# A change to a kernel

A Trainium2 kernel in raw Bass. Each change is traced through the code before it is run; then its result is given, and at the end why.

## The inputs

From the reference program:

~~~python
kernel_name = 'mk_hybrid_d1_jaxref_r8_484a71'
~~~

The reference program's inputs, by name, type and shape:

~~~text
L0_attn_a_x: float32 [4, 256, 512]
L0_attn_a_w_attn: float32 [1536, 512]
L0_attn_a_w_proj: float32 [512, 512]
L0_attn_a_adapter_wte: float32 [10, 512]
L0_attn_a_gating: float32 [1]
L0_attn_b_in_proj_w: float32 [18560, 512]
L0_attn_b_conv_w: float32 [10240, 1, 4]
L0_attn_b_conv_b: float32 [10240]
L0_attn_b_dt_bias: float32 [128]
L0_attn_b_A_log: float32 [128]
L0_attn_b_D: float32 [128]
L0_attn_b_norm_w: float32 [8192]
L0_attn_b_out_w: float32 [512, 8192]
L0_ffn_weight: float32 [512, 512]
L0_ffn_bias: float32 [512]
L0_ffn_centroids: float32 [64, 512]
L0_ffn_assignments: int32 [512]
~~~

## The kernel

This version passes the check below. Parts that the changes do not touch are left out, as marked.

~~~python
from contextlib import ExitStack
import numpy as np
import concourse.bass as bass
from concourse import mybir
F32 = mybir.dt.float32
F32R = mybir.dt.float32r
BF16 = mybir.dt.bfloat16
I32 = mybir.dt.int32
ALU = mybir.AluOpType
ACT = mybir.ActivationFunctionType
AX = mybir.AxisListType
P = 128
B, T, C = 4, 256, 512
ROWS = B * T
NT = ROWS // P
KT = C // P
EPS = 1e-5
MASKED = -1e30
HEADS, HD = 32, 16
SLOT = 32
HG = HEADS // 4
NPRE = 10
PG = 4
NCL = 64
THRESHOLD = 0.01
TEMPERATURE = 0.1
MH, MP, MN, MG, MK = 128, 64, 128, 8, 4
PAIRS = MH // 2 // MG
NXT = MH * MP // P
GHEADS = MH // MG
BLK = 3 * P
GS = MH * MP // MG
def at_least(engine, semaphore, value):
    if isinstance(value, int) and value <= 0:
        return
    engine.wait_ge(semaphore, value)
def layernorm_stats(nc, dve, x, t, stats, mv, s, base):
    dve.bn_stats(stats[:, t, :], x[:, t, :]).then_inc(s["stat"], 1)
    dve.wait_ge(s["stat"], 2 * (base + t) + 1)
    dve.bn_aggr(mv[:, t, :], stats[:, t, :]).then_inc(s["stat"], 1)
def layernorm_rstd(pool, t, mv, mhalf, s, base):
    pool.wait_ge(s["stat"], 2 * (base + t + 1))
# ... lines 43 to 48 stand in the diff
    ln = Shared()
    n = NT if full else 2
    ln.n = n
    ln.stats = ctx.enter_context(nc.sbuf_tensor(tag + "_stats", [P, NT, 6], F32))
    ln.mv = ctx.enter_context(nc.sbuf_tensor(tag + "_mv", [P, NT, 2], F32))
    ln.xn = ctx.enter_context(nc.sbuf_tensor(tag + "_xn", [P, 2, C], F32))
# ... lines 55 to 70 stand in the diff
        for k in range(KT):
            last = pe.transpose(sh.ps[:, ln.bank0 + t % 2, k * P:(k + 1) * P],
                                ln.xn[:, t % 2, k * P:(k + 1) * P], sh.ident[:, :])
        last.then_inc(ln.s["turned"], 1)
    def place(t):
        return slice((t % ln.n) * P, (t % ln.n + 1) * P)
    def psum(t):
        return sh.ps[:, ln.bank0 + t % 2, :].rearrange("p (k c) -> p k c", k=KT)
    def hi_act(act, t):
        act.wait_ge(ln.s["turned"], t + 1)
        act.copy(ln.hi[:, :, place(t)], psum(t)).then_inc(ln.s["hi"], 1)
    def lo_dve(dve, t):
# ... lines 83 to 89 stand in the diff
    for k in range(tiles):
        (lh, ll), (rh, rl) = lhs(k), rhs(k)
        pe.matmul(out, lh, rh, start=(k == 0), stop=False)
        pe.matmul(out, lh, rl, start=False, stop=False)
        last = pe.matmul(out, ll, rh, start=False, stop=(k == tiles - 1))
    return last
def setup(nc, sh, block, x_in):
    made, xin = sh.sem("setup_made"), sh.x_arrived
    @block.sync
    def _(sp):
        for t in range(NT):
            sp.dma_start(sh.x[:, t, :], x_in[t * P:(t + 1) * P, :]).then_inc(xin[t], 16)
    @block.gpsimd
    def _(pool):
        pool.memset(sh.mhalf[:, :], -0.5).then_inc(made, 1)
        pool.memset(sh.ident[:, :], 0.0).then_inc(made, 1)
        pool.memset(sh.zeros[:, :], 0.0).then_inc(made, 1)
        pool.wait_ge(made, 3)
        pool.affine_select(out=sh.ident[:, :], in_=sh.ident[:, :], compare_op=ALU.not_equal, fill=1.0,
                           base=0, pattern=[[-1, P]], channel_multiplier=1).then_inc(made, 1)
        pool.affine_select(out=sh.mask_qk[:, :], in_=sh.zeros[:, :], compare_op=ALU.is_ge, fill=MASKED,
                           base=0, pattern=[[-1, P]], channel_multiplier=1).then_inc(made, 1)
        pool.affine_select(out=sh.mask_kq[:, :], in_=sh.zeros[:, :], compare_op=ALU.is_ge, fill=MASKED,
                           base=0, pattern=[[1, P]], channel_multiplier=-1).then_inc(made, 1)
        pool.wait_ge(made, 4)
        pool.tensor_copy(sh.ident16[:, :], sh.ident[:, :]).then_inc(made, 1)
        pool.wait_ge(made, 7)
def build_attention(nc, sh, ins):
    with ExitStack() as ctx:
        def sb(name, shape, dt=F32):
            return ctx.enter_context(nc.sbuf_tensor("att_" + name, shape, dt))
        sem = lambda name: sh.sem("att_" + name)
        ps, x = sh.ps, sh.x
        q_rows = sb("q_rows", [P, NT, HEADS, SLOT])
        kT = sb("kT", [P, HG, ROWS])
        v = sb("v", [P, NT, HEADS, SLOT])
        a_bd = sb("a_bd", [P, HG, 4 * NPRE])
        av_bd = sb("av_bd", [8 * NPRE, PG, 8, HD])
        gate = sb("gate", [P, 1])
        made, misc = sem("made"), sem("misc_in")
        inner = ExitStack()
        def isb(name, shape, dt=F32):
            return inner.enter_context(nc.sbuf_tensor("att_" + name, shape, dt))
        with inner:
            ln = build_layernorm(nc, sh, inner, "ln1", 6, False)
            NRAW = 2
            wq_raw = isb("w_raw", [P, NRAW, C])
            wq_hi, wq_lo = isb("w_hi", [P, 3, KT, C], F32R), isb("w_lo", [P, 3, KT, C], F32R)
            cos, sin = isb("cos", [P, 2, HD]), isb("sin", [P, 2, HD])
            k_rows = isb("k_rows", [P, 2, HEADS, SLOT])
            rot = isb("rot", [P, 2, HEADS, HD])
            pre_raw = isb("pre_raw", [P, KT, P])
            pre_hi, pre_lo = isb("pre_hi", [P, KT, P], F32R), isb("pre_lo", [P, KT, P], F32R)
            ak_rows = isb("ak_rows", [NPRE, HEADS, SLOT])
            av_rows = isb("av_rows", [NPRE, HEADS, HD])
            w_in = [sem(f"w_in{i}") for i in range(NRAW)]
            w_hi_done, w_lo_done = sem("w_hi_done"), sem("w_lo_done")
            pre_done = sem("pre_done")
            proj, rope1, rope2, v_done = sem("proj"), sem("rope1"), sem("rope2"), sem("v_done")
            k_turned, k_out = sem("k_turned"), sem("k_out")
            ad, ad_rows, ad_turned, ad_k, ad_v = (sem("ad"), sem("ad_rows"), sem("ad_turned"), sem("ad_k"),
                                                  sem("ad_v"))
            block = inner.enter_context(nc.Block())
            chunks = [(c, k) for c in range(3) for k in range(KT)]
            @block.sync
            def _(sp):
                for n, (c, k) in enumerate(chunks):
                    at_least(sp, w_lo_done, n - NRAW + 1)
                    sp.dma_start(wq_raw[:, n % NRAW, :], ins["w_attn_T"][k * P:(k + 1) * P, c * C:(c + 1) * C])\
                      .then_inc(w_in[n % NRAW], 16)
                sp.wait_ge(made, 7)
                sp.wait_ge(ad_rows, 2)
                for s in range(8):
                    sp.dma_start(av_bd[s * NPRE:(s + 1) * NPRE, :, s, :],
                                 av_rows[:, s:HEADS:8, :]).then_inc(ad_v, 16)
                sp.wait_ge(ad_v, 8 * 16)
            @block.gpsimd
            def _(pool):
                pool.memset(pre_raw[:, :, :], 0.0).then_inc(made, 1)
                pool.memset(q_rows[:, :, :, HD:SLOT], 0.0).then_inc(made, 1)
                pool.memset(k_rows[:, :, :, HD:SLOT], 0.0).then_inc(made, 1)
                pool.memset(v[:, :, :, HD:SLOT], 0.0).then_inc(made, 1)
                pool.memset(ak_rows[:, :, :], 0.0).then_inc(made, 1)
                pool.memset(a_bd[:, :, :], 0.0).then_inc(made, 1)
                pool.memset(av_bd[:, :, :, :], 0.0).then_inc(made, 1)
# ... lines 175 to 183 stand in the diff
                for t in range(2, NT):
                    ln.rstd_pool(pool, t)
                pool.wait_ge(misc, 16 * 4)
                pool.tensor_copy(pre_hi[:, :, :], pre_raw[:, :, :]).then_inc(pre_done, 1)
                pool.wait_ge(pre_done, 1)
                pool.tensor_tensor(pre_lo[:, :, :], pre_raw[:, :, :], pre_hi[:, :, :].bitcast(F32),
                                   ALU.subtract).then_inc(pre_done, 1)
            @block.scalar
            def _(act):
                act.dma_start(cos[:, :, :], ins["cos"]).then_inc(misc, 16)
                act.dma_start(sin[:, :, :], ins["sin"]).then_inc(misc, 16)
                act.wait_ge(made, 1)
                act.dma_start(pre_raw[:, :, 0:NPRE], ins["prefix_T"]).then_inc(misc, 16)
                act.dma_start(gate[:, :], ins["gating"].partition_broadcast(P)).then_inc(misc, 16)
                def split_hi(n):
                    c, k = chunks[n]
                    act.wait_ge(w_in[n % NRAW], 16 * (n // NRAW + 1))
                    act.copy(wq_hi[:, c, k, :], wq_raw[:, n % NRAW, :]).then_inc(w_hi_done, 1)
                def v_out(t):
                    act.wait_ge(proj, 3 * t + 3)
                    act.copy(v[:, t, :, 0:HD], ps[:, (3 * t + 2) % 4, :].rearrange("p (h d) -> p h d", d=HD))\
                       .then_inc(v_done, 1)
                def k_turn_out(t):
                    for half in range(2):
# ... lines 208 to 216 stand in the diff
                for t in range(NT):
# ... lines 218 to 223 stand in the diff
                k_turn_out(NT - 1)
                act.wait_ge(ad, 2)
                act.copy(ak_rows[:, :, 0:HD], ps[0:NPRE, 0, :].rearrange("p (h d) -> p h d", d=HD))\
                   .then_inc(ad_rows, 1)
                act.copy(av_rows[:, :, :], ps[0:NPRE, 1, :].rearrange("p (h d) -> p h d", d=HD))\
                   .then_inc(ad_rows, 1)
                act.wait_ge(ad_turned, 1)
                for s in range(4):
                    act.copy(a_bd[32 * s:32 * s + 32, :, s * NPRE:(s + 1) * NPRE],
                             ps[32 * s:32 * s + 32, 2, 0:HG * NPRE].rearrange("p (g a) -> p g a", a=NPRE))\
                       .then_inc(ad_k, 1)
            @block.vector
            def _(dve):
                def rope(t, which, out):
                    n = 2 * t + which
                    bank = (3 * t + which) % 4
                    src = ps[:, bank, :].rearrange("p (h d) -> p h d", d=HD)
                    co = cos[:, t % 2, :].unsqueeze(1).broadcast_to([P, HEADS, HD])
                    sn = sin[:, t % 2, :].unsqueeze(1).broadcast_to([P, HEADS, HD])
                    dve.wait_ge(proj, 3 * t + which + 1)
                    sc = 0.25 if which == 0 else 1.0
                    dve.scalar_tensor_tensor(out=rot[:, which, :, 0:HD // 2], in0=src[:, :, HD // 2:HD], scalar=-sc,
                                             in1=sn[:, :, 0:HD // 2], op0=ALU.mult, op1=ALU.mult)
                    dve.scalar_tensor_tensor(out=rot[:, which, :, HD // 2:HD], in0=src[:, :, 0:HD // 2], scalar=sc,
                                             in1=sn[:, :, HD // 2:HD], op0=ALU.mult, op1=ALU.mult)
                    dve.scalar_tensor_tensor(out=out, in0=src, scalar=sc, in1=co, op0=ALU.mult, op1=ALU.mult)\
# ... lines 250 to 268 stand in the diff
                    rope(t, 1, k_rows[:, t % 2, :, 0:HD])
            @block.tensor
            def _(pe):
                def project(t):
                    for c in range(3):
                        n = 3 * t + c
                        if t == 0:
                            pe.wait_ge(w_lo_done, KT * (c + 1))
                        if n >= 4:
                            ot, oc = (n - 4) // 3, (n - 4) % 3
                            if oc == 2:
                                pe.wait_ge(v_done, ot + 1)
                            else:
                                pe.wait_ge(rope1, 2 * ot + oc + 1)
                        if c == 0:
                            pe.wait_ge(ln.s["lo"], t + 1)
                        three_pass(pe, ps[:, n % 4, :],
                                   lambda k: (ln.hi[:, k, ln.place(t)], ln.lo[:, k, ln.place(t)]),
                                   lambda k: (wq_hi[:, c, k, :], wq_lo[:, c, k, :])).then_inc(proj, 1)
                def turn_k(t):
                    pe.wait_ge(rope2, 2 * t + 2)
                    for half in range(2):
                        at_least(pe, k_out, 2 * (t - 1) + half + 1)
                        for g in range(4):
                            hg = 4 * half + g
                            last = pe.transpose(ps[:, 4 + half, g * P:(g + 1) * P],
                                                k_rows[:, t % 2, 4 * hg:4 * hg + 4, :], sh.ident[:, :])
                        last.then_inc(k_turned, 1)
                ln.turn_pe(pe, 0)
                for t in range(NT):
                    if t + 1 < NT:
                        ln.turn_pe(pe, t + 1)
                    project(t)
                    if t:
                        turn_k(t - 1)
                turn_k(NT - 1)
                pe.wait_ge(pre_done, 2)
                pe.wait_ge(rope2, 2 * NT)
                pe.wait_ge(v_done, NT)
                for c in range(2):
                    three_pass(pe, ps[:, c, :], lambda k: (pre_hi[:, k, :], pre_lo[:, k, :]),
# ... lines 310 to 326 left out
        with ExitStack() as inner:
# ... lines 328 to 333 left out
            def _(act):
                for n in range(4 * B):
                    b = n // 4
                    if n % 4 == 0:
                        at_least(act, scored, HG * HALVES * (b - 1))
# ... lines 339 to 343 left out
            def _(dve):
# ... lines 345 to 352 left out
            def _(pe):
                def turn_batch(b):
                    for n in range(4 * b, 4 * b + 4):
                        at_least(pe, q_out, n - 1)
                        turn_q(pe, n // 2, n % 2, ps[:, 6 + n % 2, :]).then_inc(q_turned, 1)
                turn_batch(0)
                for u, (b, hg, half) in enumerate(units):
# ... lines 360 to 362 left out
                    at_least(pe, maxed, u - 2)
# ... lines 364 to 424 left out
        def _(sp):
            for k in range(KT):
                at_least(sp, wp_lo, k - 1)
                sp.dma_start(w_raw[:, k % 2, :], ins["w_proj_T"][k * P:(k + 1) * P, :]).then_inc(wp_in[k], 16)
        @block.gpsimd
        def _(pool):
            for k in range(KT):
# ... lines 432 to 434 left out
                pool.tensor_tensor(w_lo[:, k, :], w_raw[:, k % 2, :], w_hi[:, k, :].bitcast(F32), ALU.subtract)\
                    .then_inc(wp_lo, 1)
        @block.scalar
        def _(act):
            for i in range(n_steps):
                if i < NI:
                    act.wait_ge(scored2, i + 1)
                    at_least(act, pv, i - 1)
                    act.activation(probs[:, i % 2, :, :], ps[:, 0:4, 0:BLK], ACT.Exp).then_inc(exped, 1)
                for stage, t in side.get(i, []):
                    if stage == "a_scores":
                        act.wait_ge(aux_free, first_use[(stage, t)] + 1)
                        act.activation(ea[:, t % 2, :, :], ea[:, t % 2, :, :], ACT.Exp,
                                       scale=4.0 / float(np.sqrt(np.float32(C)))).then_inc(a_exp, 1)
        @block.vector
        def _(dve):
            def bank(n):
                return ps[:, 6 + n % 2, :]
            def run(stage, t):
# ... lines 454 to 459 left out
                elif stage == "a_scores":
# ... lines 461 to 463 left out
                    dve.tensor_tensor(ea[:, t % 2, :, :], sc,
                                      am[:, t % 2, :].unsqueeze(2).broadcast_to([P, HEADS, NPRE]),
                                      ALU.subtract).then_inc(aux_free, 1)
                elif stage == "a_turn":
# ... lines 468 to 473 left out
                    dve.tensor_scalar(asum[:, t % 2, :], asum[:, t % 2, :], gate[:, 0:1], None, ALU.mult)\
                       .then_inc(a_sum, 1)
                elif stage == "a_values":
                    dve.wait_ge(a_sum, 3 * t + 3)
                    dve.tensor_tensor(ya[:, t % 3, :, :], bank(n).rearrange("p (h d) -> p h d", d=HD),
                                      asum[:, t % 2, :].unsqueeze(2).broadcast_to([P, HEADS, HD]),
                                      ALU.mult).then_inc(aux_free, 1)
                elif stage == "y_turn":
# ... lines 482 to 487 left out
                    for half in range(2):
                        dve.tensor_tensor(y[:, t % 2, hs[half], :], half_of[half][:, :, 0:HD],
                                          rsum[:, t % 2, hs[half]].unsqueeze(2).broadcast_to([P, 16, HD]),
                                          ALU.mult).then_inc(aux_free, 1)
# ... lines 492 to 494 left out
                elif stage == "y_turn2":
# ... lines 496 to 498 left out
                    dve.tensor_tensor(y_lo[:, t % 2, :, :], src, y_hi[:, t % 2, :, :].bitcast(F32), ALU.subtract)\
# ... lines 500 to 512 left out
        def _(pe):
            def scores(i):
# ... lines 515 to 517 left out
                at_least(pe, exped, i)
# ... lines 519 to 529 left out
            def values(i):
                b, hg = i // HG, i % HG
                pe.wait_ge(exped, i + 1)
                at_least(pe, pv_out, i - 1)
# ... lines 534 to 539 left out
            def run(stage, t):
# ... lines 541 to 553 left out
                for part in range(uses[stage]):
                    at_least(pe, aux_free, n + part - 1)
# ... lines 556 to 591 left out
def build_ffn(nc, sh, ins, tag):
    with ExitStack() as ctx:
        def sb(name, shape, dt=F32):
            return ctx.enter_context(nc.sbuf_tensor(f"{tag}_{name}", shape, dt))
        sem = lambda name: sh.sem(f"{tag}_{name}")
        ps, x = sh.ps, sh.x
        ln = build_layernorm(nc, sh, ctx, tag + "_ln", 6, True)
# ... lines 599 to 602 left out
        bias = sb("bias", [P, C])
        assigned, assigned_f = sb("assigned", [NCL, C], I32), sb("assigned_f", [NCL, C])
        cluster_id = sb("cluster_id", [NCL, 1])
        one_hot = sb("one_hot", [NCL, C], BF16)
        logits_T = sb("logits_T", [NCL, ROWS])
        prob = sb("prob", [P, NT, NCL])
        row = sb("row", [P, 4, NT])
        best = sb("best", [P, NCL])
        best_c = sb("best_c", [NCL, 1])
        chosen = sb("chosen", [NCL, P], BF16)
        mask, bias_m = sb("mask", [P, C]), sb("bias_m", [P, C])
        part = sb("part", [P, 2, C])
        w_in, c_in, misc = sem("w_in"), sem("c_in"), sem("misc_in")
        made, w_hi_done, w_lo_done, c_done = sem("made"), sem("w_hi_done"), sem("w_lo_done"), sem("c_done")
        hot, logits, logits_out, turned = sem("hot"), sem("logits"), sem("logits_out"), sem("turned")
        sm, ex, best_T, mask_ps, masked = sem("sm"), sem("exp"), sem("best_T"), sem("mask_ps"), sem("masked")
        dense, dense_read, summed = sem("dense"), sem("dense_read"), sem("summed")
        BANKS = [3, 4, 5, 0, 1]
        block = ctx.enter_context(nc.Block())
        @block.sync
        def _(sp):
            sp.wait_ge(made, 1)
            sp.dma_start(c_raw[:, :, 0:NCL], ins["centroids_T"]).then_inc(c_in, 16)
            sp.dma_start(w_raw[:, :, :], ins["w_ffn_T"].rearrange("(k p) n -> p k n", p=P)).then_inc(w_in, 16)
            sp.dma_start(assigned[:, :], ins["assignments"].partition_broadcast(NCL)).then_inc(misc, 16)
            sp.dma_start(bias[:, :], ins["ffn_bias"].partition_broadcast(P)).then_inc(misc, 16)
        @block.gpsimd
        def _(pool):
            pool.memset(c_raw[:, :, :], 0.0).then_inc(made, 1)
            pool.iota(cluster_id[:, :], pattern=[[0, 1]], base=0, channel_multiplier=1,
                      allow_small_or_imprecise_dtypes=True).then_inc(made, 1)
            for t in range(2):
                ln.rstd_pool(pool, t)
            pool.wait_ge(c_in, 16)
            pool.tensor_copy(c_hi[:, :, :], c_raw[:, :, :]).then_inc(c_done, 1)
            pool.wait_ge(c_done, 1)
            pool.tensor_tensor(c_lo[:, :, :], c_raw[:, :, :], c_hi[:, :, :].bitcast(F32), ALU.subtract)\
                .then_inc(c_done, 1)
            for t in range(2, NT):
                ln.rstd_pool(pool, t)
            for k in range(KT):
                pool.wait_ge(w_hi_done, k + 1)
                pool.tensor_tensor(w_lo[:, k, :], w_raw[:, k, :], w_hi[:, k, :].bitcast(F32), ALU.subtract)\
# ... lines 646 to 652 stand in the diff
                    act.copy(w_hi[:, t - NT + KT, :], w_raw[:, t - NT + KT, :]).then_inc(w_hi_done, 1)
            for half in range(2):
                act.wait_ge(logits, half + 1)
                act.copy(logits_T[:, half * 512:(half + 1) * 512], ps[0:NCL, half, :]).then_inc(logits_out, 1)
            act.wait_ge(sm, 2)
            act.activation(prob[:, :, :], prob[:, :, :], ACT.Exp, scale=1.0 / TEMPERATURE).then_inc(ex, 1)
# ... lines 659 to 671 stand in the diff
            dve.wait_ge(hot, 1)
            dve.tensor_scalar(one_hot[:, :], assigned_f[:, :], cluster_id[:, 0:1], None, ALU.is_equal)\
                .then_inc(hot, 1)
            lg = ps[:, 2, :].rearrange("p (t c) -> p t c", c=NCL)
            def wide(a):
                return a.unsqueeze(2).broadcast_to([P, NT, NCL])
            dve.wait_ge(turned, 1)
            dve.tensor_reduce(row[:, 0, :], lg, AX.X, ALU.max).then_inc(sm, 1)
            dve.wait_ge(sm, 1)
            dve.tensor_tensor(prob[:, :, :], lg, wide(row[:, 0, :]), ALU.subtract).then_inc(sm, 1)
            dve.wait_ge(ex, 1)
            dve.tensor_reduce(row[:, 1, :], prob[:, :, :], AX.X, ALU.add).then_inc(sm, 1)
            dve.wait_ge(sm, 3)
            dve.reciprocal(row[:, 2, :], row[:, 1, :]).then_inc(sm, 1)
            dve.wait_ge(sm, 4)
            dve.tensor_tensor(prob[:, :, :], prob[:, :, :], wide(row[:, 2, :]), ALU.mult).then_inc(sm, 1)
            dve.wait_ge(sm, 5)
            dve.tensor_reduce(best[:, :], prob[:, :, :].rearrange("p t c -> p c t"), AX.X, ALU.max).then_inc(sm, 1)
            dve.tensor_reduce(row[:, 0, :], prob[:, :, :], AX.X, ALU.max).then_inc(sm, 1)
            dve.wait_ge(sm, 7)
            dve.tensor_scalar(row[:, 3, :], row[:, 0, :], THRESHOLD, None, ALU.is_gt).then_inc(sm, 1)
            dve.wait_ge(best_T, 1)
            dve.tensor_reduce(best_c[:, :], ps[0:NCL, 6, 0:P], AX.X, ALU.max).then_inc(sm, 1)
            dve.wait_ge(sm, 9)
            dve.tensor_scalar(chosen[:, :], sh.zeros[0:NCL, :], best_c[:, 0:1], THRESHOLD, ALU.add, ALU.is_gt)\
                .then_inc(sm, 1)
            dve.wait_ge(mask_ps, 1)
            dve.tensor_copy(mask[:, :], ps[:, 7, :]).then_inc(masked, 1)
            dve.wait_ge(masked, 1)
            dve.tensor_tensor(bias_m[:, :], mask[:, :], bias[:, :], ALU.mult).then_inc(masked, 1)
            dve.wait_ge(masked, 2)
            for t in range(NT):
                hit = row[:, 3, t:t + 1]
                dve.wait_ge(dense, t + 1)
                dve.scalar_tensor_tensor(out=part[:, t % 2, :], in0=ps[:, BANKS[t % 5], :], scalar=hit,
                                         in1=mask[:, :], op0=ALU.mult, op1=ALU.mult).then_inc(dense_read, 1)
                dve.scalar_tensor_tensor(out=x[:, t, :], in0=bias_m[:, :], scalar=hit, in1=x[:, t, :],
                                         op0=ALU.mult, op1=ALU.add).then_inc(summed, 1)
                dve.wait_ge(dense_read, t + 1)
                dve.wait_ge(summed, t + 1)
                dve.tensor_tensor(x[:, t, :], x[:, t, :], part[:, t % 2, :], ALU.add)
        @block.tensor
        def _(pe):
            def cluster_logits(half):
                pe.wait_ge(ln.s["lo"], 4 * half + 4)
# ... lines 717 to 719 left out
                three_pass(pe, ps[:, half, :], lambda k: (c_hi[:, k, :], c_lo[:, k, :]),
                           lambda k: (ln.hi[:, k, cols], ln.lo[:, k, cols])).then_inc(logits, 1)
            def dense_rows(t):
# ... lines 723 to 726 left out
                at_least(pe, dense_read, t - 4)
                three_pass(pe, ps[:, BANKS[t % 5], :],
                           lambda k: (ln.hi[:, k, t * P:(t + 1) * P], ln.lo[:, k, t * P:(t + 1) * P]),
# ... lines 730 to 739 left out
            last.then_inc(turned, 1)
# ... lines 741 to 769 left out
def build_mixer(nc, sh, ins):
    with ExitStack() as ctx:
        def sb(name, shape, dt=F32):
            return ctx.enter_context(nc.sbuf_tensor("mix_" + name, shape, dt))
        sem = lambda name: sh.sem("mix_" + name)
# ... lines 775 to 785 left out
        with ExitStack() as inner:
            def isb(name, shape, dt=F32):
                return inner.enter_context(nc.sbuf_tensor("mdt_" + name, shape, dt))
            ln = build_layernorm(nc, sh, inner, "mln", 6, True, (xnT_hi, xnT_lo))
            w_raw, w_hi, w_lo = isb("dt_raw", [P, KT, P]), isb("dt_hi", [P, KT, P], F32R), isb("dt_lo", [P, KT, P], F32R)
            head = isb("head", [MH, 3])
            z, e, s1, w2, pl = (isb(n, [MH, ROWS]) for n in ("z", "e", "s1", "w2", "poly"))
            dt, da, cum, ones = (isb(n, [MH, ROWS]) for n in ("dt", "da", "cum", "ones"))
            parts = isb("parts", [MH, 3, ROWS], BF16)
            made, w_in, c_in, w_done = sem("dt_made"), sem("dt_w_in"), sem("dt_c_in"), sem("dt_w_done")
            proj, step, ex, split, moved = (sem("dt_proj"), sem("dt_step"), sem("dt_exp"), sem("dt_split"),
                                            sem("dt_moved"))
            turned, read = sem("dt_turned"), sem("dt_read")
            block = inner.enter_context(nc.Block())
            @block.sync
            def _(sp):
                sp.dma_start(w_raw[:, :, :].rearrange("p k c -> p (k c)"), w_stream[0, :, :]).then_inc(w_in, 16)
                sp.dma_start(head[:, 0:1], ins["dt_bias"].unsqueeze(1)).then_inc(c_in, 16)
                sp.dma_start(head[:, 1:2], ins["A_log"].unsqueeze(1)).then_inc(c_in, 16)
                sp.dma_start(consts[:, :, :], ins["consts"]).then_inc(c_in, 16)
                sp.dma_start(lead_w[:, :], ins["lead_w"]).then_inc(c_in, 16)
                sp.dma_start(norm_w[:, :, :], ins["norm_w"]).then_inc(c_in, 16)
                sp.wait_ge(c_in, 5 * 16)
                for part in range(3):
                    sp.wait_ge(split, (1, 3, 5)[part])
                    sp.dma_start(cum_parts[part, :, :], parts[:, part, :]).then_inc(moved, 16)
                sp.wait_ge(moved, 3 * 16)
            @block.gpsimd
            def _(pool):
                pool.memset(sel[:, :, :], 0.0).then_inc(made, 1)
                pool.memset(ones[:, :], 1.0).then_inc(made, 1)
                pool.wait_ge(w_in, 16)
                pool.tensor_copy(w_hi[:, :, :], w_raw[:, :, :]).then_inc(w_done, 1)
                pool.wait_ge(w_done, 1)
                pool.tensor_tensor(w_lo[:, :, :], w_raw[:, :, :], w_hi[:, :, :].bitcast(F32), ALU.subtract)\
                    .then_inc(w_done, 1)
                for t in range(NT):
                    ln.rstd_pool(pool, t)
                for part in range(3):
                    pool.wait_ge(made, 2 + part)
                    pool.affine_select(out=sel[:, :, :], in_=sel[:, :, :], compare_op=ALU.not_equal, fill=1.0,
                                       base=-part * GHEADS, pattern=[[-1, GHEADS], [0, P]], channel_multiplier=1)\
# ... lines 828 to 834 stand in the diff
                act.wait_ge(step, 3)
                act.activation(e[:, :], e[:, :], ACT.Exp).then_inc(ex, 1)
# ... lines 837 to 849 stand in the diff
                    instruction.then_inc(step, 1)
                    dve.wait_ge(step, nstep[0])
                dve.wait_ge(c_in, 5 * 16)
                for half in range(2):
                    dve.wait_ge(proj, half + 1)
                    chained(dve.tensor_scalar(z[:, half * 512:(half + 1) * 512], ps[:, half, :], head[:, 0:1], None,
                                              ALU.add))
                chained(dve.scalar_tensor_tensor(out=e[:, :], in0=z[:, :], scalar=-1.0, in1=z[:, :], op0=ALU.mult,
                                                 op1=ALU.min))
                dve.wait_ge(ex, 2)
                chained(dve.tensor_scalar(s1[:, :], e[:, :], 2.0, None, ALU.add))
                chained(dve.reciprocal(s1[:, :], s1[:, :]))
                chained(dve.tensor_tensor(s1[:, :], s1[:, :], e[:, :], ALU.mult))
                chained(dve.tensor_tensor(w2[:, :], s1[:, :], s1[:, :], ALU.mult))
                chained(dve.tensor_scalar(pl[:, :], w2[:, :], 1.0 / 15.0, None, ALU.mult))
                for n in (13, 11, 9, 7, 5, 3):
                    chained(dve.scalar_tensor_tensor(out=pl[:, :], in0=pl[:, :], scalar=1.0 / n, in1=w2[:, :],
                                                     op0=ALU.add, op1=ALU.mult))
                chained(dve.scalar_tensor_tensor(out=pl[:, :], in0=pl[:, :], scalar=1.0, in1=s1[:, :], op0=ALU.add,
                                                 op1=ALU.mult))
                chained(dve.tensor_scalar(z[:, :], z[:, :], 0.0, None, ALU.max))
                chained(dve.scalar_tensor_tensor(out=dt[:, :], in0=pl[:, :], scalar=2.0, in1=z[:, :], op0=ALU.mult,
                                                 op1=ALU.add))
                chained(dve.tensor_scalar(da[:, :], dt[:, :], head[:, 2:3], -1.0, ALU.mult, ALU.mult))
                dve.wait_ge(made, 2)
                for b in range(B):
                    tb = slice(b * T, (b + 1) * T)
                    chained(dve.tensor_tensor_scan(cum[:, tb], ones[:, tb], da[:, tb], 0.0, ALU.mult, ALU.add))
                dve.tensor_copy(parts[:, 0, :], cum[:, :]).then_inc(split, 1)
                dve.wait_ge(split, 1)
                dve.tensor_tensor(e[:, :], cum[:, :], parts[:, 0, :], ALU.subtract).then_inc(split, 1)
                dve.wait_ge(split, 2)
                dve.tensor_copy(parts[:, 1, :], e[:, :]).then_inc(split, 1)
                dve.wait_ge(split, 3)
                dve.tensor_tensor(s1[:, :], e[:, :], parts[:, 1, :], ALU.subtract).then_inc(split, 1)
                dve.wait_ge(split, 4)
                dve.tensor_copy(parts[:, 2, :], s1[:, :]).then_inc(split, 1)
                for n in range(4):
                    dve.wait_ge(turned, n + 1)
                    dst, scale = ((dt_rows, 1.0), (ncum_rows, -1.0))[n // 2]
                    dve.tensor_scalar(dst[:, 4 * (n % 2):4 * (n % 2) + 4, :],
                                      ps[:, 2 + n, :].rearrange("p (t h) -> p t h", h=MH), scale, None, ALU.mult)
            @block.tensor
            def _(pe):
# ... lines 894 to 896 left out
                for half in range(2):
                    pe.wait_ge(ln.s["lo"], 4 * half + 4)
# ... lines 899 to 902 left out
                for n in range(4):
# ... lines 904 to 909 left out
                    last.then_inc(turned, 1)
# ... lines 911 to 929 left out
        rstd = sb("rstd", [P, NT])
# ... lines 931 to 977 left out
        def _(sp):
            def load_w(n, at):
                at_least(sp, w_lo_done, n - RAW)
                sp.dma_start(w_raw[:, at % RAW, :], w_stream[bass.ds(n, 1), :, :]).then_inc(w_arrived[at % RAW], 16)
            def load_wo(g, k):
                at_least(sp, wo_lo_done, PAIRS * g + k - 1)
                sp.dma_start(wo_raw[:, k % 2, :], wo_stream[bass.ds(PAIRS * g + k, 1), :, :])\
                    .then_inc(wo_arrived[k % 2], 16)
            def body(g, first, last):
                at_least(sp, spread, GHEADS * g)
# ... lines 988 to 1001 left out
        def _(pool):
            def split_w(n, at, uses):
# ... lines 1004 to 1008 left out
                pool.tensor_tensor(w_hi[:, at % 2, :, :], raw, one, ALU.mult).then_inc(w_hi_done, 1)
                pool.wait_ge(w_hi_done, n)
                pool.tensor_tensor(w_lo[:, at % 2, :, :], raw, w_hi[:, at % 2, :, :].bitcast(F32),
                                   ALU.subtract).then_inc(w_lo_done, 1)
# ... lines 1013 to 1016 left out
            def wo_low(g, k):
                pool.wait_ge(wo_hi_done, PAIRS * g + k + 1)
                pool.tensor_tensor(wo_lo[:, k % 4, :], wo_raw[:, k % 2, :], wo_hi[:, k % 4, :].bitcast(F32),
                                   ALU.subtract).then_inc(wo_lo_done, 1)
            def gate_pair(g, k):
                pair = PAIRS * g + k
                for half in range(2):
# ... lines 1024 to 1026 left out
                    pool.tensor_tensor(gated[:, k % 2, cols], xT[:, k % 2, cols], gated[:, k % 2, cols], ALU.mult)\
                        .then_inc(y_gated, 1)
                for half in range(2):
                    cols = slice(half * 512, (half + 1) * 512)
                    pool.wait_ge(g_hi_done, 2 * pair + half + 1)
                    pool.tensor_tensor(g_lo[:, k % 4, cols], gated[:, k % 2, cols],
                                       g_hi[:, k % 4, cols].bitcast(F32), ALU.subtract).then_inc(g_lo_done, 1)
# ... lines 1034 to 1037 left out
            def group_rstd(g, at):
                pool.wait_ge(aux_free, at)
                pool.tensor_tensor(rstd[:, :], rstd[:, :], sh.mhalf[:, 0:1].broadcast_to([P, NT]), ALU.pow)\
# ... lines 1041 to 1067 left out
        def _(act):
            def tap0(n_prod, dst, w, bias, half):
                act.wait_ge(projected, 2 * (n_prod - 1) + half + 1)
                act.activation(dst[:, half * 512:(half + 1) * 512], ps[:, half, :], ACT.Identity,
                               scale=w, bias=bias).then_inc(tapped, 1)
# ... lines 1073 to 1082 left out
            def exps(g, k, a, batches):
# ... lines 1084 to 1086 left out
                for b in batches:
                    last = act.activation(decay[:, a, b, 2 * P:BLK],
                                          ps[:, 2 + b // 2, (b % 2) * T + P:(b % 2 + 1) * T],
                                          ACT.Exp, bias=cur_ncum[:, 2 * b, hc:hc + 1])
                    for i in range(2):
                        diag = decay[:, a, b, i * P:(i + 1) * P]
                        last = act.activation(diag, diag, ACT.Exp, bias=cur_ncum[:, 2 * b + i, hc:hc + 1])
                if batches[-1] == B - 1:
                    last.then_inc(exped, 1)
            def scale_wo(g, k, first):
# ... lines 1097 to 1101 left out
                act.activation(raw, raw, ACT.Identity, scale=cur_norm[:, k:k + 1]).then_inc(wo_scaled, 1)
                act.wait_ge(wo_scaled, n)
                act.activation(wo_hi[:, k % 4, :], raw, ACT.Identity).then_inc(wo_hi_done, 1)
            def high(g, k, first):
                if not (first and k < 4):
                    act.wait_ge(aux, slots_free(g, k))
                for half in range(2):
                    cols = slice(half * 512, (half + 1) * 512)
                    act.wait_ge(y_gated, 2 * (PAIRS * g + k) + half + 1)
                    act.activation(g_hi[:, k % 4, cols], gated[:, k % 2, cols], ACT.Identity).then_inc(g_hi_done, 1)
            def squares_of(g, k, g_next):
                act.wait_ge(y_gated, 2 * (PAIRS * g + k + 1))
                if k:
                    at_least(act, summed, (PAIRS - 1) * g + k - 1)
# ... lines 1116 to 1122 left out
            def body(g, first, last):
                act.wait_ge(cur_ready, g + 1)
                for k in range(PAIRS):
                    has_next = not (last and k == PAIRS - 1)
                    buf = (k + 1) % 2
                    if has_next:
                        w, bias = cur_conv(("x", k + 1))
                        tap = lambda half: tap0(n_product(g, ("x", k + 1)), xT[:, buf, :], w, bias, half)
# ... lines 1131 to 1153 left out
                if not last:
                    for kind, dst in (("b", bT), ("c", cT)):
                        w, bias = cur_conv((kind, 0))
                        for half in range(2):
                            tap0(n_product(g, (kind, 0)), dst, w, bias, half)
# ... lines 1159 to 1172 left out
        def _(dve):
            def conv_taps(n_cv, dst, w, half):
# ... lines 1175 to 1177 left out
                for shift in range(1, MK):
                    done = 6 * n_cv + 3 * half + shift
                    if shift > 1:
                        dve.wait_ge(convolved, done - 1)
                    dve.scalar_tensor_tensor(out=d[:, :, shift:T], in0=src[:, :, 0:T - shift],
                                             scalar=w[:, MK - 1 - shift:MK - shift], in1=d[:, :, shift:T],
                                             op0=ALU.mult, op1=ALU.add).then_inc(convolved, 1)
            def scale_x(before, first_head):
                for half in range(2):
                    dve.wait_ge(aux, before + half + 1)
                    dtb = dt_rows[:, 4 * half:4 * half + 4, bass.ds(first_head, 2)]
                    dve.tensor_tensor(x_dt[:, 4 * half:4 * half + 4, :].rearrange("p t (h c) -> p t h c", c=MP),
                                      aux_bank(half).rearrange("p (t h c) -> p t h c", t=4, c=MP),
                                      dtb.unsqueeze(3).broadcast_to([P, 4, 2, MP]), ALU.mult).then_inc(aux_free, 1)
# ... lines 1192 to 1194 left out
            def causal(g, k, a, first):
                head = GHEADS * g + 2 * k + a
                dve.wait_ge(spread, head + 1)
                at_least(dve, y_done, 2 * (PAIRS * g + k))
# ... lines 1199 to 1204 left out
            def mix(g, k, a):
                head = GHEADS * g + 2 * k + a
                dve.wait_ge(exped, head + 1)
                dve.tensor_tensor(decay[:, a, :, :], decay[:, a, :, :], cb[:, :, :], ALU.mult).then_inc(mixed, 1)
# ... lines 1209 to 1221 left out
            def variance(before):
                for half in range(2):
                    dve.wait_ge(aux, before + half + 1)
                    dve.tensor_scalar(rstd[:, 4 * half:4 * half + 4], aux_bank(half)[:, 0:4],
                                      1.0 / GS, EPS, ALU.mult, ALU.add).then_inc(aux_free, 1)
            def add_to_x(g, half, taken):
                dve.wait_ge(rstd_done, g + 1)
                dve.wait_ge(aux_free, taken)
                for t in range(4 * half, 4 * half + 4):
                    last = dve.scalar_tensor_tensor(out=x[:, t, :], in0=u[:, t, :], scalar=rstd[:, t:t + 1],
                                                    in1=x[:, t, :], op0=ALU.mult, op1=ALU.add)
                last.then_inc(u_read, 1)
            def body(g, first, last):
# ... lines 1235 to 1242 left out
                for k in range(PAIRS):
# ... lines 1244 to 1271 left out
                    for half in range(2):
                        dve.wait_ge(y_done, 2 * pair + half + 1)
                        cols = slice(half * 512, (half + 1) * 512)
                        dve.scalar_tensor_tensor(out=xT[:, k % 2, cols], in0=xT[:, k % 2, cols],
                                                 scalar=cur[:, d_col:d_col + 1], in1=ps[:, 4 + half, :],
                                                 op0=ALU.mult, op1=ALU.add).then_inc(y_skip, 1)
# ... lines 1278 to 1294 left out
        def _(pe):
# ... lines 1296 to 1310 left out
            def spread_cum(g, k, a, first):
# ... lines 1312 to 1314 left out
                at_least(pe, exped, head)
# ... lines 1316 to 1319 left out
            def turn_x(uses, conv, buf):
                pe.wait_ge(silu_x, conv + 1)
                for half in range(2):
                    at_least(pe, aux_free, uses + half - 1)
# ... lines 1324 to 1351 left out
            def y_of_pair(g, k, first):
                pair = PAIRS * g + k
                at_least(pe, y_skip, 2 * pair)
# ... lines 1355 to 1370 left out
            def b_dot_c(g):
                pe.wait_ge(silu_x, n_conv(g, CONVS[0]))
                for b in range(B):
                    at_least(pe, aux_free, n_aux(g, ("cb", b)) - 1)
# ... lines 1375 to 1422 left out
def build(nc, ins, out):
    with ExitStack() as ctx:
        sh = Shared()
        sh.enter = ctx.enter_context
        sh.held = []
        def sem(name):
            sh.held.append(nc.alloc_semaphore(name=name))
            return sh.held[-1]
        sh.sem = sem
        sb = lambda name, shape, dt=F32: ctx.enter_context(nc.sbuf_tensor(name, shape, dt))
        sh.ps = ctx.enter_context(nc.psum_tensor("ps", [P, 8, 512], F32))
        sh.x = sb("x", [P, NT, C])
        sh.ident, sh.ident16 = sb("ident", [P, P]), sb("ident16", [P, P], BF16)
        sh.zeros = sb("zeros", [P, P], BF16)
        sh.mask_qk, sh.mask_kq = sb("mask_qk", [P, P], BF16), sb("mask_kq", [P, P], BF16)
        sh.mhalf = sb("minus_half", [P, 1])
        sh.x_arrived = [sh.sem(f"x_arrived{t}") for t in range(NT)]
# ... lines 1440 to 1446 left out
        with nc.Block() as block:
            stored = sh.sem("stored")
            @block.sync
            def _(sp):
# ... lines 1451 to 1459 left out
def mixer_arrays(a):
    tiles = a["L0_attn_b_in_proj_w"].reshape(-1, P, KT, P).transpose(0, 3, 2, 1)
    taps = a["L0_attn_b_conv_w"].reshape(-1, P, MK)
    bias = a["L0_attn_b_conv_b"].reshape(-1, P)
# ... lines 1464 to 1466 left out
    columns = lambda tiles_: np.concatenate([taps[t] for t in tiles_] + [bias[t][:, None] for t in tiles_], axis=1)
# ... lines 1468 to 1511 left out
~~~

## The check

Each version is built for the chip and then run in the instruction-level simulator with its race detector on. The run must end, and the outputs must be finite and agree with the reference within bounds. A version can fail by a data race, a semaphore race, a deadlock, NaN or inf, wrong values, a read of memory that it has not written, or a refusal by the build. The simulator fills memory that was never written with NaN and refuses most reads of bytes that still belong to an earlier tile.

## Change 1, to the kernel above

~~~diff
--- before.py
+++ after.py
@@ -43,6 +43,8 @@
     pool.tensor_scalar(mv[:, t, 1:2], mv[:, t, 1:2], EPS, None, ALU.add).then_inc(s["veps"], 1)
     pool.wait_ge(s["veps"], base + t + 1)
     pool.tensor_tensor(mv[:, t, 1:2], mv[:, t, 1:2], mhalf[:, 0:1], ALU.pow).then_inc(s["rstd"], 1)
+    pool.wait_ge(s["rstd"], base + t + 1)
+    pool.tensor_scalar(mv[:, t, 0:1], mv[:, t, 0:1], mv[:, t, 1:2], -1.0, ALU.mult, ALU.mult).then_inc(s["shift"], 1)
 class Shared:
     pass
 def build_layernorm(nc, sh, ctx, tag, bank0, full, into=None):
@@ -55,16 +57,16 @@
     ln.hi, ln.lo = into or [ctx.enter_context(nc.sbuf_tensor(tag + name, [P, KT, n * P], F32R))
                             for name in ("_xnT_hi", "_xnT_lo")]
     ln.bank0 = bank0
-    ln.s = {k: sh.sem(f"{tag}_{k}") for k in ("stat", "veps", "rstd", "xn", "turned", "hi", "lo")}
+    ln.s = {k: sh.sem(f"{tag}_{k}") for k in ("stat", "veps", "rstd", "shift", "xn", "turned", "hi", "lo")}
     def stats_dve(dve, t):
         layernorm_stats(nc, dve, sh.x, t, ln.stats, ln.mv, ln.s, 0)
     def rstd_pool(pool, t):
         layernorm_rstd(pool, t, ln.mv, sh.mhalf, ln.s, 0)
-    def normalize_dve(dve, t):
-        dve.wait_ge(ln.s["rstd"], t + 1)
-        at_least(dve, ln.s["turned"], t - 1)
-        dve.tensor_scalar(ln.xn[:, t % 2, :], sh.x[:, t, :], ln.mv[:, t, 0:1], ln.mv[:, t, 1:2],
-                          ALU.subtract, ALU.mult).then_inc(ln.s["xn"], 1)
+    def normalize_act(act, t):
+        act.wait_ge(ln.s["shift"], t + 1)
+        at_least(act, ln.s["turned"], t - 1)
+        act.activation(ln.xn[:, t % 2, :], sh.x[:, t, :], ACT.Identity, scale=ln.mv[:, t, 1:2],
+                       bias=ln.mv[:, t, 0:1]).then_inc(ln.s["xn"], 1)
     def turn_pe(pe, t):
         pe.wait_ge(ln.s["xn"], t + 1)
         at_least(pe, ln.s["lo"], t - 1)
@@ -83,7 +85,7 @@
         dve.wait_ge(ln.s["hi"], t + 1)
         dve.tensor_tensor(ln.lo[:, :, place(t)], psum(t), ln.hi[:, :, place(t)].bitcast(F32),
                           ALU.subtract).then_inc(ln.s["lo"], 1)
-    ln.stats_dve, ln.rstd_pool, ln.normalize_dve = stats_dve, rstd_pool, normalize_dve
+    ln.stats_dve, ln.rstd_pool, ln.normalize_act = stats_dve, rstd_pool, normalize_act
     ln.turn_pe, ln.hi_act, ln.lo_dve, ln.place = turn_pe, hi_act, lo_dve, place
     return ln
 def three_pass(pe, out, lhs, rhs, tiles=KT):
@@ -175,9 +177,9 @@
                 pool.wait_ge(made, 4)
                 pool.memset(k_rows[:, :, :, HD:HD + 1], 1.0).then_inc(made, 1)
                 pool.memset(v[:, :, :, HD:HD + 1], 1.0).then_inc(made, 1)
+                for t in range(2):
+                    ln.rstd_pool(pool, t)
                 for n, (c, k) in enumerate(chunks):
-                    if k == 0 and c < 2:
-                        ln.rstd_pool(pool, c)
                     pool.wait_ge(w_hi_done, n + 1)
                     pool.tensor_tensor(wq_lo[:, c, k, :], wq_raw[:, n % NRAW, :], wq_hi[:, c, k, :].bitcast(F32),
                                        ALU.subtract).then_inc(w_lo_done, 1)
@@ -208,9 +210,11 @@
                         act.wait_ge(k_turned, 2 * t + half + 1)
                         act.copy(kT[:, 4 * half:4 * half + 4, t * P:(t + 1) * P],
                                  ps[:, 4 + half, :].rearrange("p (g c) -> p g c", g=4)).then_inc(k_out, 1)
+                ln.normalize_act(act, 0)
                 split_hi(0)
                 split_hi(1)
                 ln.hi_act(act, 0)
+                ln.normalize_act(act, 1)
                 for n in range(2, len(chunks)):
                     split_hi(n)
                 act.wait_ge(made, 9)
@@ -218,6 +222,8 @@
                     if t + 1 < NT:
                         at_least(act, proj, 3 * t)
                         ln.hi_act(act, t + 1)
+                    if t + 2 < NT:
+                        ln.normalize_act(act, t + 2)
                     v_out(t)
                     if t:
                         k_turn_out(t - 1)
@@ -250,19 +256,18 @@
                        .then_inc(rope1, 1)
                     dve.wait_ge(rope1, n + 1)
                     dve.tensor_tensor(out, out, rot[:, which, :, :], ALU.add).then_inc(rope2, 1)
-                dve.wait_ge(sh.x_arrived[0], 16)
-                ln.stats_dve(dve, 0)
+                for t in range(2):
+                    dve.wait_ge(sh.x_arrived[t], 16)
+                    ln.stats_dve(dve, t)
                 for t in range(NT):
-                    if t + 1 < NT:
-                        dve.wait_ge(sh.x_arrived[t + 1], 16)
-                        ln.stats_dve(dve, t + 1)
+                    if t + 2 < NT:
+                        dve.wait_ge(sh.x_arrived[t + 2], 16)
+                        ln.stats_dve(dve, t + 2)
                     if t == 0:
-                        ln.normalize_dve(dve, 0)
                         ln.lo_dve(dve, 0)
                         dve.wait_ge(misc, 16 * 4)
                         dve.wait_ge(made, 9)
                     if t + 1 < NT:
-                        ln.normalize_dve(dve, t + 1)
                         ln.lo_dve(dve, t + 1)
                     rope(t, 0, q_rows[:, t, :, 0:HD])
                     at_least(dve, k_turned, 2 * (t - 1))
@@ -646,7 +651,10 @@
                     .then_inc(w_lo_done, 1)
         @block.scalar
         def _(act):
+            ln.normalize_act(act, 0)
             for t in range(NT):
+                if t + 1 < NT:
+                    ln.normalize_act(act, t + 1)
                 ln.hi_act(act, t)
                 if t >= NT - KT:
                     act.wait_ge(w_in, 16)
@@ -659,13 +667,11 @@
         @block.vector
         def _(dve):
             ln.stats_dve(dve, 0)
+            ln.stats_dve(dve, 1)
             for t in range(NT):
-                if t + 1 < NT:
-                    ln.stats_dve(dve, t + 1)
-                ln.normalize_dve(dve, t)
-                if t:
-                    ln.lo_dve(dve, t - 1)
-            ln.lo_dve(dve, NT - 1)
+                if t + 2 < NT:
+                    ln.stats_dve(dve, t + 2)
+                ln.lo_dve(dve, t)
             dve.wait_ge(misc, 32)
             dve.wait_ge(made, 2)
             dve.tensor_copy(assigned_f[:, :], assigned[:, :]).then_inc(hot, 1)
@@ -828,7 +834,10 @@
                         .then_inc(made, 1)
             @block.scalar
             def _(act):
+                ln.normalize_act(act, 0)
                 for t in range(NT):
+                    if t + 1 < NT:
+                        ln.normalize_act(act, t + 1)
                     ln.hi_act(act, t)
                 act.wait_ge(c_in, 5 * 16)
                 act.activation(head[:, 2:3], head[:, 1:2], ACT.Exp).then_inc(ex, 1)
@@ -837,13 +846,11 @@
             @block.vector
             def _(dve):
                 ln.stats_dve(dve, 0)
+                ln.stats_dve(dve, 1)
                 for t in range(NT):
-                    if t + 1 < NT:
-                        ln.stats_dve(dve, t + 1)
-                    ln.normalize_dve(dve, t)
-                    if t:
-                        ln.lo_dve(dve, t - 1)
-                ln.lo_dve(dve, NT - 1)
+                    if t + 2 < NT:
+                        ln.stats_dve(dve, t + 2)
+                    ln.lo_dve(dve, t)
                 nstep = [0]
                 def chained(instruction):
                     nstep[0] += 1
~~~

### Trace

1. Hunks in order.
 - `layernorm_rstd`: adds `pool.wait_ge(s["rstd"], base + t + 1)` and an in-place Pool product on `mv[:, t, 0:1]`, incrementing `shift`.
 - `build_layernorm`: adds semaphore `shift`. `normalize_dve` becomes `normalize_act`, touching `xn`, `x`, `mv`. The export is renamed.
 - Attention pool: `rstd_pool` for tiles 0 and 1 moves ahead of the chunk loop.
 - Attention act: normalize 0, 1, then t+2 in the loop.
 - Attention vector: stats 0, 1, then t+2. Normalize is removed.
 - ffn act and vector, then mixer act and vector: normalize t+1 before `hi_act(t)`, stats two ahead, `lo_dve(t)` in plain order.

2. Arithmetic. DVE formerly gave (x − mean)·rstd. Pool now stores mean·rstd·(−1) in column 0, and the activation computes scale·x + bias = x·rstd − mean·rstd. The Trainium skill's ScalarE page says the affine is one fused multiply-add with a single rounding, with `[128,1]` pointer operands allowed. The sign and operands match. The only difference is fp32 rounding. Does this upset the `THRESHOLD` comparisons? Only a logit lying within about 1e-7 relative of a boundary could flip, so a small risk remains.

3. Operand legality. The Pool op has an SBUF fp32 input, a `[P,1]` pointer scalar of the same dtype and an immediate. No PSUM is touched. Its pointer is `mv[:, t, 1:2]`, written by the Pool `pow` just before; `wait_ge(s["rstd"], t+1)` covers that read. Column 0 comes from `bn_aggr`, covered by `wait_ge(s["stat"], 2*(t+1))`. With t=0 that is stat 2, with t=7 it is 16. DVE increments stat twice per tile in the same order as before.

4. Does anything still need the raw mean? The removed `normalize_dve` was its printed reader; `normalize_act` waits `shift >= t+1`, so it sees both new columns. The removed DVE wait on `rstd` went with the read it guarded. DVE's later `bn_aggr` calls write other t columns, so no overlap arises.

5. Arrival of x in attention. Act has no `x_arrived` wait. The chain is: DVE waits `x_arrived[t]` 16, `bn_stats` and `bn_aggr` increment stat, Pool waits stat and increments shift, Act waits shift. The path is transitive for t=0 through 7; the loop waits `x_arrived[t + 2]` for t up to 5, which reaches tile 7.

6. `xn` slots. `normalize_act(2)` writes slot 0 and needs turned >= 1, meaning tile 0 was transposed. Tile 7 writes slot 1 and needs turned >= 6, so tile 5 is read. PE waits `xn >= t+1`; only Act increments it, in order.

7. Attention start, run by hand. DVE: stats 0 and 1, stats 2, then `lo_dve(0)` on hi 1. Pool: made 4, two memsets, rstd 0 and 1, chunks. Act: shift 1, xn 1; split 0 and 1; `hi_act(0)` on turned 1, which PE supplies from xn 1; shift 2, xn 2; splits 2 to 11. Could Act and Pool lock in the splits? Split n waits its weight DMA, which waits `w_lo_done >= n-1`. Pool supplies that after `w_hi_done`, with no stats wait inside the chunk loop now. The rstd waits ahead of it need only DVE's unconditional stats 0 and 1.

8. Act trip t=0: `hi_act(1)` on turned 2 follows PE's turn 1 (xn 2). `normalize_act(2)` needs shift 3, which Pool gives after the chunks, stat 6 being already produced. turned >= 1 holds. Then `v_out(0)` needs proj 3, which PE reaches once lo 1 and w_lo_done 12 hold.

9. Middle trip t=3. Act needs shift 6 (tile 5) before `v_out(3)` and `k_turn_out(2)`. DVE's stats 5 sit at its trip 3, after `rope(2, 1)`. That rope needs proj 9−1=8 and k_turned 2. `turn_k(0)` ran at PE trip 1, needing no earlier `k_out`. Project(2) uses n=6,7,8. Their waits are v_done 1, rope1 3 and rope1 4, and lo 3 for n=6, all from earlier trips. PE's turn 3 before it needs xn 4, issued at Act trip 1, and lo 2 from DVE trip 0. No wait points back to Act trip 3.

10. Last trips. At t=6 Act runs `hi_act(7)` (proj >= 18, turned 8) and no normalize; tile 7's was at t=5 with shift 8 from stats 7 at DVE trip 5. PE's turn 7 at trip 6 needs xn 8 and lo 6; `lo_dve(5)` ran at DVE trip 4. The count is 8 normalizes, 8 hi, 8 lo.

11. `hi`/`lo` two-slot reuse and banks 6 and 7. `hi_act(t+1)` keeps `at_least(act, proj, 3 * t)`; `lo_dve` follows hi; `turn_pe` keeps `lo >= t-1`. PE writing bank 6 for tile 2 waits lo 1, after both readers of tile 0. Act's normalize uses SBUF only, adding no bank access.

12. ffn. Act: normalize 0, normalize 1, hi 0, normalize 2, hi 1, and so on. For trip t, normalize t+1 needs stats t+1, issued at DVE trip t−1 after `lo_dve(t-2)`, whose hi t−1 came at Act trip t−2. At t=6, normalize 7 needs stats from DVE trip 5, after `lo_dve(4)`, hi 5 from Act trip 4. Pool's rstd 2 to 7 sit behind only `c_in`. If PE holds for lo 4 before turn 4, Act still gets normalize 4 out, since turned 3 suffices.

13. New cross-engine hazard in ffn: Act reads `x[:, t, :]`, and DVE later writes it with `out=x[:, t, :]`. DVE has passed `dve.wait_ge(ln.s["hi"], t + 1)`; that hi follows turned, which follows xn, the completion of the read. By lo 7 all eight reads are complete.

14. Mixer has the same order of calls. Pool runs rstd after `w_in` only, and its `affine_select` steps wait on `made`. `lo_dve(7)` precedes the chained steps, so the removed trailing call loses nothing.

15. Resources: one semaphore per layernorm is added, and no SBUF. The printed allocations leave room below the 256 on the core, of which some are reserved, by a rough count, though parts are omitted. Any other caller of `layernorm_rstd` with its own dictionary would lie in left-out lines; none is printed.

16. Weighing: no cycle, unordered pair or illegal operand was found. The riskiest new access is Act's read of x and `mv` from outside DVE's queue. `act.wait_ge(ln.s["shift"], t + 1)` closes it on the read side, and DVE's hi waits close the overwrite. The forecast is that the version passes, with residual risk in omitted callers and the rounding change.

Verdict before the run: it passes the check (chance of passing: 88 in 100).

### Result

The version passed the check.

## Why change 1 passed

A near version deadlocked:

~~~text
DeadlockException: Deadlock detected!
simulate(): machine quiescent with 48 timeline(s) still parked — deadlock:
  core 0 I-101: parked on SemWait { wait: SyncWait { sync_type: semaphore, id: 122, ant_name: Some("att_w_lo_done"), wait_mode: sem_ge_imm, wait_value: Some(3), wait_reg: None }, receive_overhead_ns: 0 }
  core 0 I-150: parked on SemWait { wait: SyncWait { sync_type: semaphore, id: 121, ant_name: Some("att_w_hi_done"), wait_mode: sem_ge_imm, wait_value: Some(3), wait_reg: None }, receive_overhead_ns: 35 }
[cut]
~~~

From that version to this one:

~~~diff
--- before.py
+++ after.py
@@ -178,7 +178,7 @@
                 pool.memset(k_rows[:, :, :, HD:HD + 1], 1.0).then_inc(made, 1)
                 pool.memset(v[:, :, :, HD:HD + 1], 1.0).then_inc(made, 1)
+                for t in range(2):
+                    ln.rstd_pool(pool, t)
                 for n, (c, k) in enumerate(chunks):
-                    if k == 0 and c < 2:
-                        ln.rstd_pool(pool, c)
                     pool.wait_ge(w_hi_done, n + 1)
                     pool.tensor_tensor(wq_lo[:, c, k, :], wq_raw[:, n % NRAW, :], wq_hi[:, c, k, :].bitcast(F32),
~~~

The easiest place to break is the start of attention. Act now runs `ln.normalize_act(act, 1)` before `split_hi(2)`, and that call waits for `shift` to reach 2. Only Pool's `ln.rstd_pool(pool, 1)` supplies that value. Here both rstd calls stand before the chunk loop and need only `stat` 2 and 4. DVE issues those statistics first, after waiting only for `x_arrived[0]` and `x_arrived[1]`.

The near version kept `if k == 0 and c < 2:`, so rstd for tile 1 came at n = 4. Pool first had to pass n = 2, which waits `w_hi_done` 3. `split_hi(2)` supplies that third increment, and it stood behind Act's wait for `shift` 2, so the two engines closed a cycle. The message shows `att_w_hi_done` parked at 3, which fits Pool's n = 2. It also shows `att_w_lo_done` parked at 3, which is sync's load n = 4, with `n - NRAW + 1` = 3. Act's own park is likely in the cut part.

The rule comes from the code. Each engine block issues in order, so a producer must not stand behind a wait that its consumer meets only later. In the kernel before the change the same placement was safe, because DVE normalized and Act's weight splits never waited for tile 1's rstd.

On a chip. No chip run of this version is shown, and a pass in the simulator leaves that open.

The trace in hindsight. The forecast was right. Step 7 decided it: it asked whether Act and Pool could lock in the splits, and found that no statistics wait remains inside the chunk loop.

Two steps are false in a detail. Step 12 says "behind only `c_in`", but Pool's rstd 2 to 7 also follow `c_done` 1. Step 14 says "after `w_in` only", but `w_done` 1 stands there too. Pool itself meets both waits.

Step 15 rested on a rough semaphore count and on left-out callers. The pass settles both for this build, and also step 2's doubt about rounding near the threshold for the checked inputs.

To carry over. When a step moves to an engine whose later work feeds another engine's loop, find the increment that the step waits for. Check that its producer does not stand in that loop behind work which the moved step now delays.
